# A change to a kernel

A Trainium2 kernel in raw Bass. Each change is traced through the code before it is run; then its result is given, and at the end why.

## The inputs

The reference program's inputs, by name, type and shape:

~~~text
L0_attn_x: float32 [16, 512, 128]
L0_attn_Wq: float32 [128, 128]
L0_attn_Wk: float32 [128, 128]
L0_attn_Wv: float32 [128, 128]
L0_attn_Wo: float32 [128, 128]
L0_attn_W_down_kv: float32 [128, 32]
L0_attn_W_up_k: float32 [32, 128]
L0_attn_W_up_v: float32 [32, 128]
L0_ffn_wq: float32 [128, 128]
L0_ffn_wk: float32 [128, 128]
L0_ffn_wv: float32 [128, 128]
L0_ffn_wo: float32 [128, 128]
L0_ffn_w_router: float32 [128, 8]
L0_ffn_wg: float32 [8, 128, 384]
L0_ffn_wu: float32 [8, 128, 384]
L0_ffn_wd: float32 [8, 384, 128]
L0_ffn_g1: float32 [128]
L0_ffn_g2: float32 [128]
~~~

## The kernel

This version passes the check below. Parts that the changes do not touch are left out, as marked.

~~~python
from contextlib import ExitStack
import numpy as np
import concourse.bass as bass
from concourse import mybir
F32 = mybir.dt.float32
BF16 = mybir.dt.bfloat16
ALU = mybir.AluOpType
ACT = mybir.ActivationFunctionType
AX = mybir.AxisListType
P = 128
BATCH, SEQ, D = 16, 512, 128
HEADS, HD = 16, 8
QT = SEQ // P
LATENT = 32
EXPERTS, HIDDEN = 8, 384
# ... lines 16 to 19 left out
DECAYED, CAUSAL = 1, 2
NB = 2 * BATCH
# ... lines 22 to 44 stand in the diff
        return 16 * MAX_LOADS[DECAYED] * (s + 1)
    n = GROUPS * BATCH
    return 16 * (MAX_LOADS[DECAYED] * n + MAX_LOADS[CAUSAL] * (s - n + 1))
def prep_chain(p, kind):
    return 2 * p if kind == DECAYED else 2 * BATCH + 6 * (p - BATCH)
def wait(eng, sem, value):
    if isinstance(value, int) and value <= 0:
        return
    eng.wait_ge(sem, value)
def wait_apart(eng, passed, sem, value):
    wait(eng, sem, value)
    if not isinstance(value, int):
        eng.sem_inc(passed, 1)
# ... lines 58 to 82 left out
def attention_program(nc, t):
    ctx = ExitStack()
    with ctx:
        def sb(name, shape, dt=F32):
            return ctx.enter_context(nc.sbuf_tensor(name, shape, dt))
        def pb(name, shape, dt=F32):
# ... lines 89 to 96 stand in the diff
        decay = sb("decay", [P, 2 * SEQ - P])
# ... lines 98 to 102 left out
        ones3 = sb("ones3", [3, SEQ], BF16)
        zeros3 = sb("zeros3", [3, SEQ], BF16)
# ... lines 105 to 127 left out
        max_t = sb("max_t", [3 * HEADS_PER_GROUP, SEQ], BF16)
        inverse = sb("inverse", [P, UNITS])
        g1 = sb("g1", [P, 1])
        wq = {DECAYED: sb("wq_a", [P, D]), CAUSAL: sb("wq_f", [P, D])}
        wk = {DECAYED: sb("wk_a", [P, D]), CAUSAL: sb("wk_f", [P, D])}
        wv = {DECAYED: sb("wv_a", [P, D]), CAUSAL: sb("wv_f", [P, D])}
# ... lines 134 to 139 stand in the diff
        bank = pb("bank", [P, SEQ])
        bank_bf = bank[:, :].bitcast(BF16)
        sp_passed, dve_passed, pool_passed = sem("sp_passed"), sem("dve_passed"), sem("pool_passed")
# ... lines 143 to 148 left out
        ones_loaded = sem("ones_loaded")
# ... lines 150 to 164 left out
        rest_ready = sem("rest_ready")
# ... lines 166 to 172 stand in the diff
        maxt_made, maxt_taken = sem("maxt_made"), sem("maxt_taken")
        max_rows_loaded = sem("max_rows_loaded")
        b_scored, b_exped, b_masked = sem("b_scored"), sem("b_exped"), sem("b_masked")
        pv_done, pv_taken = sem("pv_done"), sem("pv_taken")
# ... lines 177 to 199 left out
        def _(sp):
            for dst, src in ((wk_in, t["Wk"]), (wv_in, t["Wv"]), (up_k, t["Up_k"]), (up_v, t["Up_v"]),
                             (down, t["Down"])):
                sp.dma_start(dst, src).then_inc(wkv_loaded, 16)
            for dst, src in CONSTS:
# ... lines 205 to 215 stand in the diff
                wait_apart(sp, sp_passed, maxt_taken, s + 1)
# ... lines 217 to 244 stand in the diff
                    wait_apart(sp, sp_passed, xn_ready, p)
                    wait_apart(sp, sp_passed, y_ready, b - 1)
                    if kn == CAUSAL:
                        wait_apart(sp, sp_passed, y_stored, 16 * (p - BATCH + 1))
                    src = t["x"][p] if kn == DECAYED else t["x1"][p - BATCH]
                    sp.dma_start(x_in[:, :, :], src.rearrange("(t p) d -> p t d", p=P)).then_inc(x_loaded, 16)
                if kn == CAUSAL and ka == DECAYED:
                    wait_apart(sp, sp_passed, k_taken, BATCH)
                    sp.dma_start(grow[:, :], t["cosines"]).then_inc(rope_loaded, 16)
# ... lines 254 to 265 stand in the diff
                    wait_apart(sp, sp_passed, y_ready, q)
                    if kp == CAUSAL:
                        wait_apart(sp, sp_passed, ln_stored, 16 * (q - BATCH + 1))
                    src = t["x"][q] if kp == DECAYED else t["ln_x1"][q - BATCH]
                    sp.dma_start(residual[:, :, :], src.rearrange("(t p) d -> p t d", p=P))\
# ... lines 271 to 283 stand in the diff
                    sp.dma_start(dst.rearrange("(t p) d -> p t d", p=P), y[:, :, :]).then_inc(y_stored, 16)
            run_stream(sp, body)
            wait_apart(sp, sp_passed, y_stored, 16 * NB)
            wait_apart(sp, sp_passed, ln_stored, 16 * BATCH)
        @block.tensor
        def _(pe):
# ... lines 290 to 296 left out
            pe.wait_ge(fold_taken, 3)
# ... lines 298 to 313 stand in the diff
                h, n = HEADS_PER_GROUP * g + j, 64 * b + UNITS * g + u
# ... lines 315 to 331 stand in the diff
                if m == 0:
                    pe.wait_ge(b_masked, 64 * b + UNITS * g + HEADS_PER_GROUP * (kt + 1))
                if kt == 0 and m == 0:
                    wait(pe, pv_taken, GROUPS * b + g)
                    pe.wait_ge(v_taken, b + 1)
                cut = P * (kt + 1)
                up = (P * kt, SEQ, cut if kind == DECAYED else 0)
                pieces = [up, (0, cut, 0)] if kind == DECAYED else [up]
                if m == len(pieces):
# ... lines 341 to 347 stand in the diff
                        probs[:, slot, at:at + end - first],
                        start=(kt == 0 and m == 0), stop=(kt == QT - 1 and m == len(pieces) - 1))
                if m == len(pieces) - 1:
                    last.then_inc(pv_done, 1)
            def body(b, par, ka, kp, kn):
                p, q = b + 1, b - 1
                free = [(ot_taken, 4 * b - 3) if kp else (v_taken, b + 1) if ka else (fold_taken, 4)]
                def take_bank(taken, value):
                    wait(pe, *free[0])
                    free[0] = (taken, value)
                for g in range(GROUPS):
# ... lines 359 to 365 stand in the diff
                            for qt in range(QT):
                                last = nc.tensor.transpose(
# ... lines 368 to 374 stand in the diff
                            for qt in range(QT):
# ... lines 376 to 382 stand in the diff
                            else:
                                pe.wait_ge(xr_ready, p - BATCH + 1)
                            src = xn if kn == DECAYED else xr
# ... lines 386 to 422 stand in the diff
                                last = nc.tensor.matmul(bank[:, P * qt:P * (qt + 1)], o_t[:, P * qt:P * (qt + 1)],
                                                        wo[kp][:, :], start=True, stop=True)
                            last.then_inc(y_made, 1)
                        if ka:
# ... lines 427 to 436 stand in the diff
            for n, (dst, src) in enumerate(((wkv_t, bank[:, 0:P]), (down_t, bank[0:LATENT, 0:P]),
                                            (wk[DECAYED][:, :], bank[:, 0:P]), (wv[DECAYED][:, :], bank[:, 0:P]))):
                act.wait_ge(fold_made, n + 1)
                nc.scalar.activation(dst, src, ACT.Copy).then_inc(fold_taken, 1)
            def body(b, par, ka, kp, kn):
                p, q = b + 1, b - 1
                for g in range(GROUPS):
# ... lines 444 to 450 stand in the diff
                              .then_inc(y_taken, 1)
                        if now:
                            nb, ng, _, kind = now
                            kt = u // HEADS_PER_GROUP
# ... lines 455 to 469 stand in the diff
                            if not (isinstance(mb, int) and s == 0):
                                kb = DECAYED if isinstance(mb, int) and s <= GROUPS * BATCH else kind
# ... lines 472 to 478 stand in the diff
                            if kn == DECAYED:
# ... lines 480 to 483 left out
                        if kn:
                            for i, (sg, su) in enumerate(SPLIT_AT[kn]):
                                n = tensors_before(p, kn) + i
                                if (g, u) == (sg, su):
                                    act.wait_ge(scaled_ready, n + 1)
                                    wait(act, parts_stored, 48 * tensors_before(p, kn))
                                    nc.scalar.activation(parts[:, i, 0, :], scaled[:, i, :], ACT.Copy)\
                                      .then_inc(part0_ready, 1)
                                if (g, u) == (sg, su + 2):
# ... lines 493 to 506 stand in the diff
            run_stream(act, body)
        @block.vector
        def _(dve):
            def link(n, ins):
# ... lines 511 to 517 stand in the diff
            link(4, nc.vector.tensor_copy(ident_bf[:, :], ident[:, :]))
            nc.vector.tensor_scalar(wq[DECAYED][:, :], wq[DECAYED][:, :],
                                    float(1.0 / (np.sqrt(np.float32(D)) + 1e-8)), None, ALU.mult)
            link(5, nc.vector.tensor_scalar(wq[CAUSAL][:, :], wq[CAUSAL][:, :], HD ** -0.5, None, ALU.mult))
            half = HD // 2
# ... lines 523 to 528 left out
            link(7, nc.vector.memset(values[0][:, :, :, :], 1.0))
            link(8, nc.vector.memset(values[1][:, :, :, :], 1.0))
            def body(b, par, ka, kp, kn):
                p, q = b + 1, b - 1
# ... lines 533 to 543 stand in the diff
                            nc.vector.tensor_tensor(scaled[:, 3, :], bank[:, :], grow[:, :], ALU.mult)\
# ... lines 545 to 551 stand in the diff
                            nc.vector.tensor_tensor(y[:, :, :].rearrange("p t d -> p (t d)"), bank[:, :],
                                                    residual[:, :, :].rearrange("p t d -> p (t d)"), ALU.add)\
                              .then_inc(y_taken, 1)
                        if ka:
                            j, qt = divmod(u, QT)
# ... lines 557 to 559 left out
                            wait_apart(dve, dve_passed, a_scored, 64 * b + UNITS * g + u + 1)
                            if ka == DECAYED:
                                table, op, keys = decay[:, SEQ - P - P * qt:2 * SEQ - P - P * qt], ALU.mult, SEQ
                            else:
                                keys = P * (qt + 1)
                                table, op = causal[:, SEQ - keys:SEQ], ALU.add
                            nc.vector.tensor_tensor_reduce(
                                out=junk[:, u % 2, 0:keys], in0=score_a[u % 2][:, 0:keys], in1=table, scale=1.0, scalar=NEG,
                                op0=op, op1=ALU.max, accum_out=maxima[:, g, qt, j:j + 1]).then_inc(a_maxed, 1)
                        if (g, u) == (0, 2) and kn:
# ... lines 570 to 574 left out
                            wait_apart(dve, dve_passed, chain_done, prep_chain(p, kn))
# ... lines 576 to 582 stand in the diff
                                wait(dve, ln_stored, 16 * (p - BATCH))
                                wait(dve, xr_ready, p - BATCH)
                            for i in range(QT):
# ... lines 586 to 592 stand in the diff
                            inv = inverse[:, :].rearrange("p (t j) -> p t j", t=QT)
                            nc.vector.reciprocal(inv, view[:, :, :, HD]).then_inc(inverse_ready, 1)
                            dve.wait_ge(inverse_ready, s + 1)
                            if before[1] == 0:
                                wait(dve, oo_made, before[0])
                            h = HEADS_PER_GROUP * before[1]
# ... lines 599 to 605 stand in the diff
                                nc.vector.tensor_tensor(scaled[:, 0, :], bank[:, :], grow[:, :], ALU.mult)\
# ... lines 607 to 611 left out
                            else:
                                if ka == DECAYED:
# ... lines 614 to 624 stand in the diff
                        if kn:
                            for i, (sg, su) in enumerate(SPLIT_AT[kn]):
                                if (g, u) == (sg, su + 1):
# ... lines 628 to 634 stand in the diff
                            last.then_inc(y_bn_done, 1)
                            wait_apart(dve, dve_passed, y_bn_done, q + 1)
# ... lines 637 to 643 stand in the diff
                                                               y_rstd[:, i:i + 1], ALU.subtract, ALU.mult)
                            last.then_inc(y_normed, 1)
                        if (g, u) == (3, 6) and kp == CAUSAL:
# ... lines 647 to 649 left out
        @block.gpsimd
# ... lines 651 to 664 stand in the diff
                                            pattern=[[-1, P]], channel_multiplier=1)
# ... lines 666 to 671 left out
            def split_maxima(grp):
# ... lines 673 to 675 left out
                part = [max_parts[:, :, i, :] for i in range(3)]
                wait_apart(pool, pool_passed, a_maxed, 64 * b + UNITS * (g + 1))
# ... lines 678 to 680 left out
                nc.gpsimd.tensor_copy(part[0], rest).then_inc(max_chain, 1)
                wait_apart(pool, pool_passed, max_chain, 5 * s + 2)
                nc.gpsimd.tensor_tensor(rest2, rest, part[0], ALU.subtract).then_inc(max_chain, 1)
                wait_apart(pool, pool_passed, max_chain, 5 * s + 3)
                nc.gpsimd.tensor_copy(part[1], rest2).then_inc(max_chain, 1)
                wait_apart(pool, pool_passed, max_chain, 5 * s + 4)
                nc.gpsimd.tensor_tensor(part[2], rest2, part[1], ALU.subtract).then_inc(max_chain, 1)
            def body(b, par, ka, kp, kn):
                p, q = b + 1, b - 1
                for g in range(GROUPS):
                    now = finishing(b, g, par, ka, kp)
                    maxed = scored(b, g, par, ka, kp)
                    if maxed:
                        split_maxima(maxed)
                    for u in range(UNITS):
                        if now:
                            mask(now, u)
                        if (g, u) == (0, 2) and kn:
# ... lines 699 to 706 left out
                            if kn == CAUSAL:
# ... lines 708 to 716 left out
# ... lines 717 to 734 stand in the diff
                        if kn:
                            for i, (sg, su) in enumerate(SPLIT_AT[kn]):
                                if (g, u) == (sg, su + 3):
# ... lines 738 to 751 stand in the diff
                              .then_inc(y_ready, 1)
            run_stream(pool, body)
def experts_program(nc, t):
    ctx = ExitStack()
    with ctx:
        def sb(name, shape, dt=F32):
            return ctx.enter_context(nc.sbuf_tensor(name, shape, dt))
        def pb(name, shape, dt=F32):
            return ctx.enter_context(nc.psum_tensor(name, shape, dt))
        def sem(name):
            return ctx.enter_context(nc.semaphore(name))
# ... lines 763 to 799 left out
        sp_passed, dve_passed, pool_passed = sem("sp_passed"), sem("dve_passed"), sem("pool_passed")
# ... lines 801 to 833 left out
        def _(sp):
# ... lines 835 to 843 left out
            def body(n, par, more):
                real = not (isinstance(n, int) and n < 0)
                if real:
                    wait_apart(sp, sp_passed, out_ready, n - 1)
                    wait_apart(sp, sp_passed, x1_loaded, 16 * n)
                    sp.dma_start(x1[par][:, :, :], rows(t["x1"], n)).then_inc(x1_loaded, 16)
                if more and real:
                    wait_apart(sp, sp_passed, down_taken, EXPERTS * n)
                    wait_apart(sp, sp_passed, h_loaded, 16 * (n + 1))
                    sp.dma_start(h_in[1 - par][:, :, :], rows(t["h"], n + 1)).then_inc(h_loaded, 16)
                if real:
                    wait_apart(sp, sp_passed, out_ready, n + 1)
                    sp.dma_start(rows(t["out"], n), acc[par][:, :, :]).then_inc(out_stored, 16)
            run_groups(sp, body)
            wait_apart(sp, sp_passed, out_stored, 16 * BATCH)
# ... lines 859 to 928 left out
        def _(dve):
            dve.wait_ge(weights_loaded, 16 * NW)
            def body(n, par, more):
                real = not (isinstance(n, int) and n < 0)
                def add_up(x):
                    m = EXPERTS * n + x
                    dve.wait_ge(down_made, m + 1)
                    if x == 0:
                        dve.wait_ge(route_b, ROUTE * (n + 1))
                        wait(dve, out_stored, 16 * (n - 1))
# ... lines 939 to 945 left out
                for x in range(EXPERTS):
# ... lines 947 to 963 left out
                    if x == 6 and more:
                        k = ROUTE * (n + 1)
                        dve.wait_ge(e_ready, n + 2)
                        wide = [P, QT, EXPERTS, EXPERTS]
# ... lines 968 to 993 left out
                    for c in range(HC):
# ... lines 995 to 997 left out
                        if c == 0:
                            wait(dve, down_made, EXPERTS * n + x - 1)
# ... lines 1000 to 1020 left out
        def _(pool):
            nc.gpsimd.memset(half[:, :], -0.5).then_inc(half_ready, 1)
            wait_apart(pool, pool_passed, half_ready, 1)
            def body(n, par, more):
# ... lines 1025 to 1040 left out
                if real:
# ... lines 1042 to 1047 left out
                    nc.gpsimd.tensor_tensor(acc[par][:, :, :], acc[par][:, :, :], x1[par][:, :, :], ALU.add)\
# ... lines 1049 to 1055 stand in the diff
    experts_program(nc, t)
# ... lines 1057 to 1092 left out
~~~

## The check

Each version is built for the chip and then run in the instruction-level simulator with its race detector on. The run must end, and the outputs must be finite and agree with the reference within bounds. A version can fail by a data race, a semaphore race, a deadlock, NaN or inf, wrong values, a read of memory that it has not written, or a refusal by the build. The simulator fills memory that was never written with NaN and refuses most reads of bytes that still belong to an earlier tile. The race detector takes semaphore waits and drains, with what follows from them, as order. Queue order serves between TensorE's matmuls and transposes, except in the row-tile case below; on another engine it does not order a compute instruction's write after an earlier compute instruction's read, whatever the distance. It also counts as data races, when nothing orders them, two engines on one PSUM bank and 32-partition quadrant, reads included; two matmuls from different row tiles of one tiling mode into one bank and quadrant; and two Pool instructions in which different Q7 cores both read or both write the same 16 partitions, the cores being counted from each operand's start partition. A wait on an engine's compute instruction covers its earlier compute instructions. Most reads of SBUF or PSUM bytes last written under another tensor's name are refused, padding included.

## Change 1, to the kernel above

~~~diff
--- before.py
+++ after.py
@@ -22,23 +22,20 @@
 HEADS_PER_GROUP = 4
 GROUPS = HEADS // HEADS_PER_GROUP
 UNITS = HEADS_PER_GROUP * QT
-PROBS = 8
-Q_RUNS = [(0, 3), (0, 2), (0, 1)]
-K_RUNS = [(0, 1), (0, 1), (0, 1), (1, 1), (1, 1), (2, 1)]
-TERM_ROWS = 6 * HD
+TERMS = 6
+Q_RUNS = [(0, 3, 0), (3, 5, 0), (5, 6, 0)]
+K_RUNS = [(0, 3, 0), (3, 5, 1), (5, 6, 2)]
+TERM_ROWS = TERMS * HD
 MAX_ROW = TERM_ROWS
 Q_UP, K_DOWN, Q_DOWN, K_UP = range(4)
 STACKS = {DECAYED: [Q_UP, Q_DOWN, K_DOWN, K_UP], CAUSAL: [Q_UP, K_DOWN]}
-SPLIT_AT = {DECAYED: [(1, 2), (1, 5), (1, 8), (1, 11)], CAUSAL: [(1, 3), (2, 0)]}
-LOADS = {DECAYED: 2 * (len(Q_RUNS) + len(K_RUNS)) + 1, CAUSAL: len(Q_RUNS) + len(K_RUNS) + 1}
+SPLIT_AT = {DECAYED: [(1, 2), (1, 5), (1, 8), (1, 11)], CAUSAL: [(1, 5), (2, 2)]}
+NEAR_LOADS = 3
+FAR_LOADS = 2
 MAX_LOADS = {DECAYED: 6, CAUSAL: 3}
 PREP_CHAIN = {DECAYED: 2, CAUSAL: 6}
 def tensors_before(p, kind):
     return 4 * p if kind == DECAYED else 4 * BATCH + 2 * (p - BATCH)
-def stack_loads(p, kind):
-    if kind == DECAYED:
-        return 16 * LOADS[DECAYED] * (p + 1)
-    return 16 * (LOADS[DECAYED] * BATCH + LOADS[CAUSAL] * (p - BATCH + 1))
 def max_loads(b, g, kind):
     s = GROUPS * b + g
     if kind == DECAYED:
@@ -89,8 +86,9 @@
             return ctx.enter_context(nc.psum_tensor(name, shape, dt))
         def sem(name):
             return ctx.enter_context(nc.semaphore(name))
-        stack = [sb(f"stack{i}", [P, 4, HEADS, SEQ], BF16) for i in range(2)]
-        probs = sb("probs", [P, PROBS, SEQ + P])
+        near = [sb(f"near{i}", [P, 2, HEADS, SEQ], BF16) for i in range(2)]
+        far = sb("far", [P, 2, HEADS, SEQ], BF16)
+        probs = sb("probs", [P, UNITS, SEQ + P])
         scaled = sb("scaled", [P, 4, SEQ])
         parts = sb("parts", [P, 4, 3, SEQ], BF16)
         values = [sb(f"values{i}", [P, QT, HEADS, HD + 1]) for i in range(2)]
@@ -134,6 +132,8 @@
         wo = {DECAYED: sb("wo_a", [P, D]), CAUSAL: sb("wo_f", [P, D])}
         wq_rot = sb("wq_rot", [P, HEADS, HD])
         wk_rot = sb("wk_rot", [P, HEADS, HD])
+        def stacked(par, k):
+            return near[par][:, k, :, :] if k < 2 else far[:, k - 2, :, :]
         score_a = [pb(f"score_a{i}", [P, SEQ]) for i in range(2)]
         score_b = [pb(f"score_b{i}", [P, 2 * SEQ]) for i in range(2)]
         heads_sum = pb("heads_sum", [P, SEQ])
@@ -166,7 +166,7 @@
         part1_ready = sem("part1_ready")
         part2_ready = sem("part2_ready")
         parts_stored = sem("parts_stored")
-        stacks_loaded = sem("stacks_loaded")
+        near_loaded, far_loaded = sem("near_loaded"), sem("far_loaded")
         ln_stored = sem("ln_stored")
         a_scored, a_maxed = sem("a_scored"), sem("a_maxed")
         max_chain = sem("max_chain")
@@ -205,11 +205,10 @@
                 sp.dma_start(dst[:, :], src).then_inc(consts_loaded, 16)
             wait_apart(sp, sp_passed, pool_setup, 2)
             wait_apart(sp, sp_passed, dve_setup, 2)
-            for i in range(2):
-                for k in (K_DOWN, K_UP):
-                    sp.dma_start(stack[i][MAX_ROW:MAX_ROW + 3, k, :, :],
-                                 ones3[:, :].unsqueeze(1).to_broadcast([3, HEADS, SEQ])).then_inc(ones_loaded, 16)
-            wait_apart(sp, sp_passed, ones_loaded, 64)
+            for keys in (stacked(0, K_DOWN), stacked(1, K_DOWN), stacked(0, K_UP)):
+                sp.dma_start(keys[MAX_ROW:MAX_ROW + 3, :, :],
+                             ones3[:, :].unsqueeze(1).to_broadcast([3, HEADS, SEQ])).then_inc(ones_loaded, 16)
+            wait_apart(sp, sp_passed, ones_loaded, 48)
             def load_max_rows(grp):
                 b, g, par, kind = grp
                 s = GROUPS * b + g
@@ -217,28 +216,34 @@
                 h = HEADS_PER_GROUP * g
                 for q in (Q_UP, Q_DOWN)[:1 if kind == CAUSAL else 2]:
                     for i in range(3):
-                        sp.dma_start(stack[par][MAX_ROW + i:MAX_ROW + i + 1, q, h:h + HEADS_PER_GROUP, :],
+                        sp.dma_start(stacked(par, q)[MAX_ROW + i:MAX_ROW + i + 1, h:h + HEADS_PER_GROUP, :],
                                      max_t[HEADS_PER_GROUP * i:HEADS_PER_GROUP * (i + 1), :])\
                           .then_inc(max_rows_loaded, 16)
-            def store_parts(p, kind, i):
-                n = tensors_before(p, kind) + i
-                wait_apart(sp, sp_passed, part2_ready, n + 1)
-                if kind == CAUSAL or not (isinstance(p, int) and p == 0):
-                    wait_apart(sp, sp_passed, stacks_loaded, stack_loads(p - 1, DECAYED if (isinstance(p, int) and p <= BATCH) else kind))
+            def store_parts(p, kind, par, i):
+                wait_apart(sp, sp_passed, part2_ready, tensors_before(p, kind) + i + 1)
                 k = STACKS[kind][i]
-                for j in range(3):
-                    sp.dma_start(t["scratch"][k, :, j, :, :], parts[:, i, j, :]).then_inc(parts_stored, 16)
-            def load_stacks(p, kind, par):
+                dst = t["scratch"][par, k].rearrange("h d n s -> (h d) n s")
+                for first, end, part in Q_RUNS if k in (Q_UP, Q_DOWN) else K_RUNS:
+                    n = end - first
+                    src = parts[:, i, 0:n, :] if k in (Q_UP, Q_DOWN) else \
+                        parts[:, i, part:part + 1, :].to_broadcast([P, n, SEQ])
+                    sp.dma_start(dst[:, first:end, :], src).then_inc(parts_stored, 16)
+            def load_stack(par, k, h0, h1, signal):
+                src = t["scratch"][par, k, h0:h1].rearrange("h d n s -> (d n) h s")
+                sp.dma_start(stacked(par, k)[0:TERM_ROWS, h0:h1, :], src).then_inc(signal, 16)
+            def load_near(p, kind, par):
                 wait_apart(sp, sp_passed, parts_stored, 48 * (tensors_before(p, kind) + len(STACKS[kind])))
                 wait_apart(sp, sp_passed, b_scored, 64 * (p - 1))
-                for k in STACKS[kind]:
-                    row = 0
-                    for first, n in (Q_RUNS if k in (Q_UP, Q_DOWN) else K_RUNS):
-                        src = t["scratch"][k, :, first:first + n, :, :].rearrange("h t d n -> (t d) h n")
-                        sp.dma_start(stack[par][row:row + HD * n, k, :, :], src).then_inc(stacks_loaded, 16)
-                        row += HD * n
-                sp.dma_start(stack[par][MAX_ROW:MAX_ROW + 3, Q_UP, :, :],
-                             zeros3[:, :].unsqueeze(1).to_broadcast([3, HEADS, SEQ])).then_inc(stacks_loaded, 16)
+                load_stack(par, Q_UP, 0, HEADS, near_loaded)
+                load_stack(par, K_DOWN, 0, HEADS, near_loaded)
+                sp.dma_start(stacked(par, Q_UP)[MAX_ROW:MAX_ROW + 3, :, :],
+                             zeros3[:, :].unsqueeze(1).to_broadcast([3, HEADS, SEQ])).then_inc(near_loaded, 16)
+            def load_far(b, g, par):
+                wait_apart(sp, sp_passed, b_scored, 64 * (b - 1) + UNITS * (g + 1))
+                wait_apart(sp, sp_passed, far_loaded, 16 * FAR_LOADS * (GROUPS * b + g))
+                h = HEADS_PER_GROUP * g
+                load_stack(par, Q_DOWN, h, h + HEADS_PER_GROUP, far_loaded)
+                load_stack(par, K_UP, h, h + HEADS_PER_GROUP, far_loaded)
             def body(b, par, ka, kp, kn):
                 p, q = b + 1, b - 1
                 if kn:
@@ -254,12 +259,16 @@
                     sp.dma_start(shrink[:, :], t["sines"]).then_inc(rope_loaded, 16)
                 if kp:
                     load_max_rows(scored(b, 0, par, ka, kp))
+                if ka == DECAYED:
+                    load_far(b, 1, par)
                 if kn == CAUSAL:
                     wait_apart(sp, sp_passed, xn_ready, p + 1)
                     sp.dma_start(t["ln_x1"][p - BATCH].rearrange("(t p) d -> p t d", p=P), xn[:, :, :])\
                       .then_inc(ln_stored, 16)
                 if ka:
                     load_max_rows(scored(b, 1, par, ka, kp))
+                if ka == DECAYED:
+                    load_far(b, 2, par)
                 if kp:
                     if kn:
                         wait_apart(sp, sp_passed, xn_ready, p + 1)
@@ -271,13 +280,17 @@
                       .then_inc(residual_loaded, 16)
                 if kn:
                     for i in range(len(STACKS[kn])):
-                        store_parts(p, kn, i)
+                        store_parts(p, kn, 1 - par, i)
                 if ka:
                     load_max_rows(scored(b, 2, par, ka, kp))
+                if ka == DECAYED:
+                    load_far(b, 3, par)
                 if kn:
-                    load_stacks(p, kn, 1 - par)
+                    load_near(p, kn, 1 - par)
                 if ka:
                     load_max_rows(scored(b, 3, par, ka, kp))
+                if kn == DECAYED:
+                    load_far(p, 0, 1 - par)
                 if kp:
                     wait_apart(sp, sp_passed, y_ready, q + 1)
                     dst = t["x1"][q] if kp == DECAYED else t["h"][q - BATCH]
@@ -298,16 +311,16 @@
             nc.tensor.matmul(bank[:, 0:P], down_t, up_v, start=True, stop=True).then_inc(fold_made, 1)
             pe.wait_ge(fold_taken, 4)
             pe.wait_ge(dve_setup, 8)
-            pe.wait_ge(ones_loaded, 64)
+            pe.wait_ge(ones_loaded, 48)
             def score_for_max(b, par, kind, g, u):
                 j, qt = divmod(u, QT)
                 h, n = HEADS_PER_GROUP * g + j, 64 * b + UNITS * g + u
                 wait(pe, a_maxed, n - 1)
                 if g == 0 and u == 0:
-                    pe.wait_ge(stacks_loaded, stack_loads(b, kind))
+                    pe.wait_ge(near_loaded, 16 * NEAR_LOADS * (b + 1))
                 keys = SEQ if kind == DECAYED else P * (qt + 1)
-                nc.tensor.matmul(score_a[u % 2][:, 0:keys], stack[par][:, Q_UP, h, P * qt:P * (qt + 1)],
-                                 stack[par][:, K_DOWN, h, 0:keys], start=True, stop=True).then_inc(a_scored, 1)
+                nc.tensor.matmul(score_a[u % 2][:, 0:keys], stacked(par, Q_UP)[:, h, P * qt:P * (qt + 1)],
+                                 stacked(par, K_DOWN)[:, h, 0:keys], start=True, stop=True).then_inc(a_scored, 1)
             def score_minus_max(grp, u):
                 b, g, par, kind = grp
                 kt, j = divmod(u, HEADS_PER_GROUP)
@@ -315,17 +328,19 @@
                 wait(pe, b_exped, n - 1)
                 if u == 0:
                     pe.wait_ge(max_rows_loaded, max_loads(b, g, kind))
+                    if kind == DECAYED:
+                        pe.wait_ge(far_loaded, 16 * FAR_LOADS * (GROUPS * b + g + 1))
                 ps, cut = score_b[u % 2], P * (kt + 1)
                 keys = slice(P * kt, cut)
                 if kind == DECAYED:
-                    nc.tensor.matmul(ps[:, SEQ - cut:SEQ], stack[par][:, K_DOWN, h, keys],
-                                     stack[par][:, Q_UP, h, 0:cut], start=True, stop=True)
-                    nc.tensor.matmul(ps[:, SEQ:2 * SEQ - P * kt], stack[par][:, K_UP, h, keys],
-                                     stack[par][:, Q_DOWN, h, P * kt:SEQ], start=True, stop=True)\
+                    nc.tensor.matmul(ps[:, SEQ - cut:SEQ], stacked(par, K_DOWN)[:, h, keys],
+                                     stacked(par, Q_UP)[:, h, 0:cut], start=True, stop=True)
+                    nc.tensor.matmul(ps[:, SEQ:2 * SEQ - P * kt], stacked(par, K_UP)[:, h, keys],
+                                     stacked(par, Q_DOWN)[:, h, P * kt:SEQ], start=True, stop=True)\
                       .then_inc(b_scored, 1)
                 else:
-                    nc.tensor.matmul(ps[:, SEQ:2 * SEQ - P * kt], stack[par][:, K_DOWN, h, keys],
-                                     stack[par][:, Q_UP, h, P * kt:SEQ], start=True, stop=True)\
+                    nc.tensor.matmul(ps[:, SEQ:2 * SEQ - P * kt], stacked(par, K_DOWN)[:, h, keys],
+                                     stacked(par, Q_UP)[:, h, P * kt:SEQ], start=True, stop=True)\
                       .then_inc(b_scored, 1)
             def sum_values(grp, kt, m):
                 b, g, par, kind = grp
@@ -341,7 +356,7 @@
                     return
                 first, end, at = pieces[m]
                 for j in range(HEADS_PER_GROUP):
-                    slot = (HEADS_PER_GROUP * kt + j) % PROBS
+                    slot = HEADS_PER_GROUP * kt + j
                     last = nc.tensor.matmul(
                         heads_sum[32 * j:32 * j + HD + 1, first:end],
                         values[par][:, kt, HEADS_PER_GROUP * g + j, :],
@@ -359,7 +374,7 @@
                     now, before = finishing(b, g, par, ka, kp), flushed(b, g, par, ka, kp)
                     maxed = scored(b, g, par, ka, kp)
                     for u in range(UNITS):
-                        if u == 3 and maxed:
+                        if u == 4 and maxed:
                             s = GROUPS * maxed[0] + maxed[1]
                             take_bank(maxt_taken, s + 1)
                             pe.wait_ge(max_chain, 5 * (s + 1))
@@ -368,7 +383,7 @@
                                     bank_bf[0:3 * HEADS_PER_GROUP, P * qt:P * (qt + 1)],
                                     max_parts[:, qt, :, :].rearrange("p a j -> p (a j)"), ident_bf[:, :])
                             last.then_inc(maxt_made, 1)
-                        if u == 7 and before:
+                        if u == 9 and before:
                             s = GROUPS * before[0] + before[1]
                             take_bank(ot_taken, s + 1)
                             pe.wait_ge(pv_taken, s + 1)
@@ -376,7 +391,7 @@
                                 last = nc.tensor.transpose(bank[:, P * qt:P * (qt + 1)],
                                                            heads_t[:, P * qt:P * (qt + 1)], ident[:, :])
                             last.then_inc(ot_made, 1)
-                        if (g, u) == (0, 9) and kn:
+                        if (g, u) == (0, 12) and kn:
                             take_bank(xt_taken, p + 1)
                             if kn == DECAYED:
                                 pe.wait_ge(xn_ready, p + 1)
@@ -386,37 +401,37 @@
                             for qt in range(QT):
                                 last = nc.tensor.transpose(bank[:, P * qt:P * (qt + 1)], src[:, qt, :], ident[:, :])
                             last.then_inc(xt_made, 1)
-                        if (g, u) == (0, 12) and kn:
+                        if (g, u) == (0, 15) and kn:
                             take_bank(q_taken, p + 1)
                             pe.wait_ge(xt_taken, p + 1)
                             nc.tensor.matmul(bank[:, :], wq[kn][:, :], x_t[:, :], start=True, stop=True)\
                               .then_inc(q_made, 1)
-                        if (g, u) == (0, 15) and kn == CAUSAL:
+                        if (g, u) == (1, 1) and kn == CAUSAL:
                             take_bank(qrot_taken, p - BATCH + 1)
                             nc.tensor.matmul(bank[:, :], wq_rot[:, :, :].rearrange("p h d -> p (h d)"), x_t[:, :],
                                              start=True, stop=True).then_inc(qrot_made, 1)
-                        if (g, u) == ((0, 15) if kn == DECAYED else (1, 9)) and kn:
+                        if (g, u) == ((1, 1) if kn == DECAYED else (1, 12)) and kn:
                             take_bank(k_taken, p + 1)
                             nc.tensor.matmul(bank[:, :], wk[kn][:, :], x_t[:, :], start=True, stop=True)\
                               .then_inc(k_made, 1)
-                        if (g, u) == (1, 12) and kn == CAUSAL:
+                        if (g, u) == (1, 15) and kn == CAUSAL:
                             take_bank(krot_taken, p - BATCH + 1)
                             nc.tensor.matmul(bank[:, :], wk_rot[:, :, :].rearrange("p h d -> p (h d)"), x_t[:, :],
                                              start=True, stop=True).then_inc(krot_made, 1)
-                        if (g, u) == (2, 9) and kn:
+                        if (g, u) == (2, 12) and kn:
                             take_bank(v_taken, p + 1)
                             for kt in range(QT):
                                 last = nc.tensor.matmul(bank[:, P * kt:P * (kt + 1)], x_t[:, P * kt:P * (kt + 1)],
                                                         wv[kn][:, :], start=True, stop=True)
                             last.then_inc(v_made, 1)
-                        if (g, u) == (2, 12) and kp:
+                        if (g, u) == (2, 15) and kp:
                             take_bank(oo_taken, q + 1)
                             pe.wait_ge(ot_taken, GROUPS * b)
                             for qt in range(QT):
                                 last = nc.tensor.transpose(bank[:, P * qt:P * (qt + 1)],
                                                            o[:, qt, :, :].rearrange("p h d -> p (h d)"), ident[:, :])
                             last.then_inc(oo_made, 1)
-                        if (g, u) == (2, 15) and kp:
+                        if (g, u) == (3, 1) and kp:
                             take_bank(y_taken, q + 1)
                             pe.wait_ge(oo_taken, q + 1)
                             for qt in range(QT):
@@ -427,10 +442,11 @@
                             score_for_max(b, par, ka, g, u)
                         if now:
                             score_minus_max(now, u)
-                        if u in (1, 3) and before:
-                            sum_values(before, QT - 1, (u - 1) // 2)
-                        if u >= 5 and u % 2 and now:
-                            sum_values(now, (u - 5) // 4, (u - 5) // 2 % 2)
+                        if u in (1, 3, 5) and before:
+                            n = (u + UNITS - 7) // 2
+                            sum_values(before, n // 2, n % 2)
+                        if u >= 7 and u % 2 and now:
+                            sum_values(now, (u - 7) // 4, (u - 7) // 2 % 2)
             run_stream(pe, body)
         @block.scalar
         def _(act):
@@ -444,7 +460,7 @@
                     now, before = finishing(b, g, par, ka, kp), flushed(b, g, par, ka, kp)
                     maxed = scored(b, g, par, ka, kp)
                     for u in range(UNITS):
-                        if (g, u) == (3, 0) and kp == DECAYED:
+                        if (g, u) == (3, 3) and kp == DECAYED:
                             act.wait_ge(y_made, q + 1)
                             wait(act, y_stored, 16 * q)
                             nc.scalar.activation(y[:, :, :].rearrange("p t d -> p (t d)"), bank[:, :], ACT.Copy)\
@@ -455,15 +471,15 @@
                             wide = SEQ + P if kind == DECAYED else SEQ - P * kt
                             first = SEQ - P * (kt + 1) if kind == DECAYED else SEQ
                             act.wait_ge(b_scored, 64 * nb + UNITS * ng + u + 1)
-                            wait(act, pv_done, 16 * nb + 4 * ng + kt - 1)
-                            nc.scalar.activation(probs[:, u % PROBS, 0:wide], score_b[u % 2][:, first:first + wide],
+                            wait(act, pv_done, 16 * nb + 4 * ng + kt - 3)
+                            nc.scalar.activation(probs[:, u, 0:wide], score_b[u % 2][:, first:first + wide],
                                                  ACT.Exp).then_inc(b_exped, 1)
-                        if u == 4 and before:
+                        if u == 6 and before:
                             s = GROUPS * before[0] + before[1]
                             act.wait_ge(pv_done, QT * (s + 1))
                             wait(act, ot_made, s)
                             nc.scalar.activation(heads_t[:, :], heads_sum[:, :], ACT.Copy).then_inc(pv_taken, 1)
-                        if u == 4 and maxed:
+                        if u == 5 and maxed:
                             mb, mg, _, kind = maxed
                             s = GROUPS * mb + mg
                             act.wait_ge(maxt_made, s + 1)
@@ -472,7 +488,7 @@
                                 act.wait_ge(max_rows_loaded, max_loads(mb, mg - 1, kb))
                             nc.scalar.activation(max_t[:, :], bank_bf[0:3 * HEADS_PER_GROUP, 0:SEQ], ACT.Copy)\
                               .then_inc(maxt_taken, 1)
-                        if (g, u) == (0, 10) and kn:
+                        if (g, u) == (0, 13) and kn:
                             act.wait_ge(xt_made, p + 1)
                             wait(act, v_made, p)
                             wait(act, y_made, b - 1)
@@ -493,14 +509,14 @@
                                     act.wait_ge(rest_ready, n + 1)
                                     nc.scalar.activation(parts[:, i, 1, :], scaled[:, i, :], ACT.Copy)\
                                       .then_inc(part1_ready, 1)
-                        if (g, u) == (2, 10) and kn:
+                        if (g, u) == (2, 13) and kn:
                             act.wait_ge(v_made, p + 1)
                             wait(act, pv_done, 16 * b)
                             act.wait_ge(dve_setup, 8)
                             nc.scalar.activation(values[1 - par][:, :, :, 0:HD],
                                                  bank[:, :].rearrange("p (t h d) -> p t h d", t=QT, h=HEADS),
                                                  ACT.Copy).then_inc(v_taken, 1)
-                        if (g, u) == (2, 13) and kp:
+                        if (g, u) == (3, 0) and kp:
                             act.wait_ge(oo_made, q + 1)
                             act.wait_ge(v_made, min(p + 1, NB) if isinstance(p, int) else p + 1)
                             nc.scalar.activation(o_t[:, :], bank[:, :], ACT.Copy).then_inc(oo_taken, 1)
@@ -511,7 +527,8 @@
                 ins.then_inc(dve_setup, 1)
                 dve.wait_ge(dve_setup, n)
             link(1, nc.vector.memset(ones3[:, :], 1.0))
-            link(2, nc.vector.memset(stack[0][:, :, :, :].rearrange("p a h n -> p (a h n)").bitcast(F32), 0.0))
+            nc.vector.memset(near[0][:, :, :, :].rearrange("p a h n -> p (a h n)").bitcast(F32), 0.0)
+            link(2, nc.vector.memset(far[:, :, 0:HEADS // 2, :].rearrange("p a h n -> p a (h n)").bitcast(F32), 0.0))
             dve.wait_ge(wkv_loaded, 16 * 5)
             link(3, nc.vector.tensor_tensor(wkv, wk_in, wv_in, ALU.add))
             dve.wait_ge(consts_loaded, 16 * len(CONSTS))
@@ -533,11 +550,11 @@
                 for g in range(GROUPS):
                     before = flushed(b, g, par, ka, kp)
                     for u in range(UNITS):
-                        if (g, u) == (1, 0) and kn == CAUSAL:
+                        if (g, u) == (1, 3) and kn == CAUSAL:
                             dve.wait_ge(qrot_made, p - BATCH + 1)
                             nc.vector.tensor_tensor(scaled[:, 2, :], bank[:, :], shrink[:, :], ALU.mult)\
                               .then_inc(qrot_taken, 1)
-                        if (g, u) == (1, 0) and kn == DECAYED:
+                        if (g, u) == (1, 3) and kn == DECAYED:
                             dve.wait_ge(k_made, p + 1)
                             nc.vector.tensor_tensor(scaled[:, 2, :], bank[:, :], shrink[:, :], ALU.mult)\
                               .then_inc(scaled_ready, 1)
@@ -545,7 +562,7 @@
                               .then_inc(scaled_ready, 1)
                             dve.wait_ge(scaled_ready, 4 * (p + 1))
                             dve.sem_inc(k_taken, 1)
-                        if (g, u) == (3, 0) and kp == CAUSAL:
+                        if (g, u) == (3, 3) and kp == CAUSAL:
                             dve.wait_ge(y_made, q + 1)
                             dve.wait_ge(y_stored, 16 * q)
                             dve.wait_ge(residual_loaded, 16 * (q + 1))
@@ -576,7 +593,7 @@
                             for i in range(QT):
                                 last = nc.vector.bn_aggr(moments[:, i, :], bn[:, i, :])
                             last.then_inc(moments_ready, 1)
-                        if (g, u) == (0, 5) and kn:
+                        if (g, u) == (0, 7) and kn:
                             wait_apart(dve, dve_passed, chain_done, prep_chain(p, kn) + 2)
                             wait(dve, xt_made, p)
                             if kn == CAUSAL:
@@ -586,7 +603,7 @@
                                 last = nc.vector.tensor_scalar(xn[:, i, :], x_in[:, i, :], moments[:, i, 0:1],
                                                                rstd[:, i:i + 1], ALU.subtract, ALU.mult)
                             last.then_inc(xn_ready, 1)
-                        if u == 8 and before:
+                        if u == 10 and before:
                             s = GROUPS * before[0] + before[1]
                             dve.wait_ge(ot_made, s + 1)
                             view = bank[:, :].rearrange("p (t j e) -> p t j e", t=QT, j=HEADS_PER_GROUP)
@@ -599,7 +616,7 @@
                             nc.vector.tensor_tensor(o[:, :, h:h + HEADS_PER_GROUP, :], view[:, :, :, 0:HD],
                                                     inv.unsqueeze(3).to_broadcast([P, QT, HEADS_PER_GROUP, HD]),
                                                     ALU.mult).then_inc(ot_taken, 1)
-                        if (g, u) == (0, 13) and kn:
+                        if (g, u) == (1, 0) and kn:
                             dve.wait_ge(q_made, p + 1)
                             wait(dve, part2_ready, tensors_before(p, kn))
                             if kn == DECAYED:
@@ -614,11 +631,11 @@
                                     dve.wait_ge(rope_loaded, 32)
                                 nc.vector.tensor_tensor(scaled[:, 0, :], bank[:, :], grow[:, :], ALU.mult)\
                                   .then_inc(q_taken, 1)
-                        if (g, u) == (1, 10) and kn == CAUSAL:
+                        if (g, u) == (1, 13) and kn == CAUSAL:
                             dve.wait_ge(k_made, p + 1)
                             nc.vector.tensor_tensor(scaled[:, 1, :], bank[:, :], grow[:, :], ALU.mult)\
                               .then_inc(k_taken, 1)
-                        if (g, u) == (1, 13) and kn == CAUSAL:
+                        if (g, u) == (2, 0) and kn == CAUSAL:
                             dve.wait_ge(krot_made, p - BATCH + 1)
                             nc.vector.tensor_tensor(scaled[:, 3, :], bank[:, :], shrink[:, :], ALU.mult)\
                               .then_inc(krot_taken, 1)
@@ -628,7 +645,7 @@
                                     dve.wait_ge(part0_ready, tensors_before(p, kn) + i + 1)
                                     nc.vector.tensor_tensor(scaled[:, i, :], scaled[:, i, :], parts[:, i, 0, :],
                                                             ALU.subtract).then_inc(rest_ready, 1)
-                        if (g, u) == (3, 2) and kp == DECAYED:
+                        if (g, u) == (3, 4) and kp == DECAYED:
                             dve.wait_ge(y_taken, q + 1)
                             for i in range(QT):
                                 last = nc.vector.bn_stats(y_bn[:, i, :], y[:, i, :])
@@ -637,7 +654,7 @@
                             for i in range(QT):
                                 last = nc.vector.bn_aggr(y_moments[:, i, :], y_bn[:, i, :])
                             last.then_inc(y_moments_ready, 1)
-                        if (g, u) == (3, 6) and kp == DECAYED:
+                        if (g, u) == (3, 8) and kp == DECAYED:
                             dve.wait_ge(y_chain, 2 * (q + 1))
                             for i in range(QT):
                                 last = nc.vector.tensor_scalar(y[:, i, :], y[:, i, :], y_moments[:, i, 0:1],
@@ -651,14 +668,15 @@
         def _(pool):
             nc.gpsimd.memset(zeros3[:, :], 0.0)
             nc.gpsimd.memset(minus_half[:, :], -0.5).then_inc(pool_setup, 1)
-            nc.gpsimd.memset(stack[1][:, :, :, :].rearrange("p a h n -> p (a h n)").bitcast(F32), 0.0)\
+            nc.gpsimd.memset(near[1][:, :, :, :].rearrange("p a h n -> p (a h n)").bitcast(F32), 0.0)
+            nc.gpsimd.memset(far[:, :, HEADS // 2:HEADS, :].rearrange("p a h n -> p a (h n)").bitcast(F32), 0.0)\
               .then_inc(pool_setup, 1)
             wait_apart(pool, pool_passed, pool_setup, 2)
             def mask(grp, u):
                 b, g, _, kind = grp
                 kt, j = divmod(u, HEADS_PER_GROUP)
                 wait_apart(pool, pool_passed, b_exped, 64 * b + UNITS * g + u + 1)
-                tile = probs[:, u % PROBS, :]
+                tile = probs[:, u, :]
                 if kind == DECAYED:
                     low, high = tile[:, P * kt:P * (kt + 1)], tile[:, P * (kt + 1):P * (kt + 2)]
                     nc.gpsimd.affine_select(out=low, in_=low, compare_op=ALU.is_ge, fill=0.0, base=0,
@@ -717,18 +735,18 @@
                                 wait_apart(pool, pool_passed, chain_done, c + 5)
                                 nc.gpsimd.tensor_tensor(rms[:, :], small[:, 3, :], minus_half[:, :], ALU.pow)\
                                   .then_inc(chain_done, 1)
-                        if (g, u) == (0, 6) and kn == CAUSAL:
+                        if (g, u) == (0, 7) and kn == CAUSAL:
                             wait_apart(pool, pool_passed, chain_done, prep_chain(p, kn) + 6)
                             wait_apart(pool, pool_passed, xn_ready, p + 1)
                             wait_apart(pool, pool_passed, xt_made, p)
                             nc.gpsimd.tensor_tensor(xr[:, :, :], xn[:, :, :],
                                                     rms[:, :].unsqueeze(2).to_broadcast([P, QT, D]), ALU.mult)\
                               .then_inc(xr_ready, 1)
-                        if (g, u) == (1, 1) and kn == CAUSAL:
+                        if (g, u) == (1, 3) and kn == CAUSAL:
                             wait_apart(pool, pool_passed, qrot_taken, p - BATCH + 1)
                             nc.gpsimd.tensor_tensor(scaled[:, 0, :], scaled[:, 0, :], scaled[:, 2, :], ALU.add)\
                               .then_inc(scaled_ready, 1)
-                        if (g, u) == (1, 14) and kn == CAUSAL:
+                        if (g, u) == (2, 1) and kn == CAUSAL:
                             wait_apart(pool, pool_passed, krot_taken, p - BATCH + 1)
                             nc.gpsimd.tensor_tensor(scaled[:, 1, :], scaled[:, 1, :], scaled[:, 3, :], ALU.add)\
                               .then_inc(scaled_ready, 1)
@@ -738,14 +756,14 @@
                                     wait_apart(pool, pool_passed, part1_ready, tensors_before(p, kn) + i + 1)
                                     nc.gpsimd.tensor_tensor(parts[:, i, 2, :], scaled[:, i, :], parts[:, i, 1, :],
                                                             ALU.subtract).then_inc(part2_ready, 1)
-                        if (g, u) == (3, 2) and kp == DECAYED:
+                        if (g, u) == (3, 4) and kp == DECAYED:
                             wait_apart(pool, pool_passed, y_moments_ready, q + 1)
                             nc.gpsimd.tensor_scalar(y_small[:, :], y_moments[:, :, 1], LN_EPS, None, ALU.add)\
                               .then_inc(y_chain, 1)
                             wait_apart(pool, pool_passed, y_chain, 2 * q + 1)
                             nc.gpsimd.tensor_tensor(y_rstd[:, :], y_small[:, :], minus_half[:, :], ALU.pow)\
                               .then_inc(y_chain, 1)
-                        if (g, u) == (3, 6) and kp == DECAYED:
+                        if (g, u) == (3, 8) and kp == DECAYED:
                             wait_apart(pool, pool_passed, y_normed, q + 1)
                             wait_apart(pool, pool_passed, residual_loaded, 16 * (q + 1))
                             nc.gpsimd.tensor_tensor(y[:, :, :], y[:, :, :], residual[:, :, :], ALU.add)\
@@ -1049,7 +1067,7 @@
                       .then_inc(out_ready, 1)
             run_groups(pool, body)
 def sandwich_kernel(nc, t):
-    t["scratch"] = nc.dram_tensor("split_parts", (4, HEADS, 3, HD, SEQ), BF16, kind="Internal").ap()
+    t["scratch"] = nc.dram_tensor("split_terms", (2, 4, HEADS, HD, TERMS, SEQ), BF16, kind="Internal").ap()
     for name in ("x1", "ln_x1", "h"):
         t[name] = nc.dram_tensor(f"kept_{name}", (BATCH, SEQ, D), F32, kind="Internal").ap()
     attention_program(nc, t)
~~~

### Trace

1. Hunks in order.
- Constants: `PROBS` goes, run tuples become (first, end, part), `SPLIT_AT[CAUSAL]` moves, `stack_loads` goes.
- Buffers: `near0`, `near1` and one `far` replace two stacks; `probs` gets 16 slots; `stacked` maps k 0,1 to near and 2,3 to far; `near_loaded` and `far_loaded` replace `stacks_loaded`.
- SP: three ones DMAs, `store_parts` into `scratch[par, k]`, `load_near`, `load_far`, new issue points.
- PE: waits on the new semaphores, sums later by two units, later turns for `bank`.
- ACT: `pv_done` bound kt-3, moved copies.
- DVE and Pool: split memsets, moved units, slot u.
- DRAM: scratch is (2, 4, 16, 8, 6, 512).

2. Space per partition. Before: 2·65536 + 8·640·4 = 151552 bytes. After: 3·32768 + 16·640·4 = 139264 bytes. It shrinks, and PSUM is untouched.

3. Do query and key terms still pair? Row = 6d+n on both sides. Q takes parts 0,1,2 | 0,1 | 0; K takes 0,0,0 | 1,1 | 2. Products are q0k0, q1k0, q2k0, q0k1, q1k1, q0k2, as before. `(h d)` of the scratch has 128 rows and matches the partitions of `parts`. `(d n)` merges because d steps 6·512. Load shapes are [48, 16, 512] or [48, 4, 512] on both sides. The key source repeats through a broadcast, which a DMA source may do. Three DMAs per tensor keep the count at 48.

4. Are rows 48 to 127 written before PE reads them? DVE zeroes `near[0]` and heads 0..7 of `far`; Pool zeroes `near[1]` and heads 8..15. Each half slice has h,n contiguous (step 512), so `(h n)` is 4096 bf16, or 2048 words. The near memsets carry no increment, but a wait on the following instruction of that engine covers them. SP waits `pool_setup` 2 and `dve_setup` 2, then sends ones to three key stacks, 48 in all. PE waits `ones_loaded` 48. `load_near` zeroes rows 48..50 of Q_UP; the max rows fill Q_DOWN in `far`. All rows have a writer.

5. The group schedule is partly left out. The printed values fix it: `ot_taken, 4 * b - 3` at the start of body b, and `ot_taken` 4b before the `o` transpose in group 2, put `flushed(b,2)` at (b-1,3). The PE and Pool roles then give scored(b,g) one group back, finishing two and flushed three.

6. Can `load_far` overwrite far heads still being read? It waits `b_scored` 64(b-1)+16(g+1), the end of the same heads in batch b-1. For b=0 the values are -48, -32, -16 and 0, all skipped. For (5,2) it is 304, batch 4 group 2 complete. `load_max_rows` for (b,g) has no such wait of its own, but every `load_far(b,g)` precedes it on SP: (b,0) at the end of body b-1, (b,1) before scored(b,2), (b,2) before scored(b,3), (b,3) before body b+1. SP has therefore already passed the wait.

7. Does the far load reach PE? PE waits 32(4b+g+1). SP waits 32(4b+g) before issuing, so later increments cannot fill an earlier target; this respects the Trainium skill's warning on two DMAs sharing a semaphore, since both loads of a group are waited for together. Last decayed batch: body 14 loads (15,0), body 15 loads 1, 2 and 3, final value 2048. Causal groups do not wait on it.

8. `near_loaded` is 48(b+1). `load_near(p)` waits `b_scored` 64b, the end of batch b-1, which last used `near[1-par]` and had its max rows waited for by PE. Could a later load meet PE's target? SP has passed `maxt_taken` for batch b by then, hence PE has passed its near wait. Exact.

9. `store_parts` lost its wait on the loads. Body b writes `scratch[1-par]`, read before by batch b-1. Near reads: `maxt_taken` for (b,0) implies PE saw `near_loaded` 48(b+1). Far reads: `load_far(b,2)` waited `far_loaded` 32(4b+2), past batch b-1's 32·4b. With ka CAUSAL there is no such self-wait, but causal stores touch only Q_UP and K_DOWN. No DRAM race results.

10. Does SP's new order deadlock? Body b asks: `load_far(b,1)` needs (b-1,1), finished in body b-1; `load_far(b,2)` needs (b-1,2), finished in group 0; `load_far(b,3)` and `load_near` need 64b, reached in group 1; `load_far(p,0)` needs 64b+16, reached in group 2. PE wants (b,0) at group 2, (b,1) at group 3, (b,2) and (b,3) in body b+1. Each was issued earlier. Causal stores end on Pool (2,5), before PE's demand for rows (b,1) at (3,0).

11. `probs`. Unit u reuses slot u of the previous group, whose sum kt is count 4(s-1)+kt+1 = 4s+kt-3, exactly the new ACT wait. Sums: u=7,9 are kt0, 11,13 kt1, 15 kt2; then n=5,6,7 at u=1,3,5 are (2,1), (3,0), (3,1). All eight are covered. ACT at u=8 needs kt2, issued at u=1. PE's kt0 at u=7 waits `pv_taken` s, from ACT u=6, which needs sums through u=5. No cycle, and `heads_sum` is emptied before it restarts.

12. `bank` turns: maxt 4→ACT 5; ot 9→DVE 10; xt (0,12)→ACT 13; q (0,15)→DVE (1,0); k or qrot (1,1)→DVE (1,3); causal k (1,12)→13; krot (1,15)→(2,0); v (2,12)→13; oo (2,15)→ACT (3,0); y (3,1)→(3,3), before maxt (3,4). At (3,0) ACT's exp needs only PE's (3,0). The last turn of a body is still ot of group 3, matching 4b-3; for b=0 it is `v_taken` 1.

13. Splits: causal i=0 needs Pool (1,3), ACT at (1,5); i=1 needs Pool (2,1), ACT at (2,2). Decayed tensors 2,3 are ready at (1,3), used from (1,8). DVE's `part2_ready` wait still protects `scaled`. `o_t` at (3,0) waits `v_made`. The y chain runs (3,3), (3,4), (3,8) on every engine. The left-out DVE lines for the decayed q copy are not judged.

14. No fault was found. The riskiest access is the single `far` buffer rewritten per head group while the other batch finishes; `wait_apart(sp, sp_passed, b_scored, 64 * (b - 1) + UNITS * (g + 1))` closes it, with SP order carrying it to the max rows. The forecast is a pass, with some risk left in unseen lines.

Verdict before the run: it passes the check (chance of passing: 85 in 100).

### Result

The version passed the check.

## Why change 1 passed

A near version failed with a semaphore race:

~~~text
SemaphoreRace: PE (I-995) waits for semaphore $136 far_loaded >= 64, which can be met by SP (I-100) (incremented it to 48), SP (I-101) (incremented it to 64) and also by SP (I-134) (incremented it to 112), SP (I-135) (incremented it to 128): on hardware the wait may pass after either.
~~~

From that version to this one:

~~~diff
--- before.py
+++ after.py
@@ -241,4 +241,5 @@
             def load_far(b, g, par):
                 wait_apart(sp, sp_passed, b_scored, 64 * (b - 1) + UNITS * (g + 1))
+                wait_apart(sp, sp_passed, far_loaded, 16 * FAR_LOADS * (GROUPS * b + g))
                 h = HEADS_PER_GROUP * g
                 load_stack(par, Q_DOWN, h, h + HEADS_PER_GROUP, far_loaded)
~~~

The riskiest new thing is the shared counter `far_loaded`. `load_far` adds two loads of 16 per head group, and PE waits `far_loaded` >= 16·`FAR_LOADS`·(4b+g+1). For batch 0 the wait `b_scored, 64 * (b - 1) + UNITS * (g + 1)` is -48, -32, -16 and 0, which `wait` skips, so it holds back none of batch 0's far loads.

The line `wait_apart(sp, sp_passed, far_loaded, 16 * FAR_LOADS * (GROUPS * b + g))` keeps earlier groups' loads complete before the next pair is issued. The near version lacks only this line. Its message shows PE waiting for 64, the target of (0,1). It can be met by the increments to 48 and 64, that group's own pair, and also by those to 112 and 128, the pair of (0,3). Reaching 64 then does not prove that the (0,1) rows landed.

The rule is in the message: increments of later loads must not be able to meet an earlier wait. The Trainium skill's DMA page gives the physical ground: a DMA's engines finish independently, so two DMAs in flight on one semaphore can fill each other's count. For (0,3) the line waits for 96, so every load of (0,1) is complete before that pair is issued. The near version on a chip: not run. Why the message names (0,3) rather than (0,2) is not shown.

The trace in hindsight. Step 7 decided it: "SP waits 32(4b+g) before issuing, so later increments cannot fill an earlier target". That is the line the near version lacks, and PE's target for (0,1), 64, recounts correctly. Step 14 ranked the overwrite of `far` above it and named the `b_scored` wait; the message concerns the `far_loaded` wait.

Step 13 is false in "(3,3), (3,4), (3,8) on every engine": ACT has (3,3), Pool has (3,4) and (3,8), and PE forms y at (3,1). The order still holds through the semaphores.

Step 5 inferred the group schedule from printed values because its helper functions are left out, and step 13 left the decayed q copy unjudged. The pass settles both doubts for the simulator.

To carry over. When loads are split into several batches on one counting semaphore, check for each batch whether the next can be issued before the earlier target is reached, above all in first trips where a guard value at or below zero is skipped.
